# Prologue weight loading, bias add split by pair, and reordered attention loop and last-batch steps across all engines

A Trainium2 kernel in raw Bass, reviewed for correctness before it was run.

## The reference

~~~python
import numpy as np
import jax
import jax.numpy as jnp
def _softmax(x, axis=-1):
    return jax.nn.softmax(x, axis=axis)
def _gelu(x):
    return jax.nn.gelu(x, approximate=True)
def _silu(x):
    return jax.nn.silu(x)
def _sigmoid(x):
    return jax.nn.sigmoid(x)
def _layernorm(x, axis=-1, eps=1e-05):
    m = jnp.mean(x, axis=axis, keepdims=True)
    v = jnp.var(x, axis=axis, keepdims=True)
    return (x - m) / jnp.sqrt(v + eps)
def _scatter_add(tgt, idx, src, axis=0):
    return tgt.at[idx].add(src)
def _segment_sum(src, seg, n):
    return jax.ops.segment_sum(src, seg, n)
kernel_name = 'mk_lm_tower_d1_tok_ids1024_r4_9ceb83'
def setup_inputs(seed: int=0):
    np.random.seed(seed)
    _w = jnp.asarray
    def _rec_inputs():
        import jax
        import jax.numpy as jnp
        _rk = jax.random.key(seed)
        x = jax.random.randint(jax.random.fold_in(_rk, 1), (8, 512), 0, 12564, jnp.int32)
        return x
    x = _rec_inputs()
    def _L0_tok_setup():
        import jax, jax.numpy as jnp
        import numpy as np
        SCALING = 16.0 / 8.0
        key = jax.random.key(seed)
        k1, k2, k3, k4 = jax.random.split(key, 4)
        V, D, R = (50257, 256, 8)
        B, S = (8, 512)
        x = jax.random.randint(k1, (B, S), 0, V, dtype=jnp.int32)
        W = jax.random.normal(k2, (V, D), dtype=jnp.float32)
        lora_A = jax.random.normal(k3, (R, V), dtype=jnp.float32)
        lora_B = jax.random.normal(k4, (D, R), dtype=jnp.float32)
        return {'x': x, 'W': W, 'lora_A': lora_A, 'lora_B': lora_B}
    _L0_tok_all = _L0_tok_setup()
    _L0_tok_in = {k: v for k, v in _L0_tok_all.items() if k in ('W', 'lora_A', 'lora_B')}
    del _L0_tok_all
    def _L0_attn_setup():
        import jax, jax.numpy as jnp
        import numpy as np
        PI = float(np.pi)
        EPS = 1e-06
        key = jax.random.key(seed)
        k1, k2, k3, k4, k5 = jax.random.split(key, 5)
        B, T, D, H, Dh = (4, 1024, 256, 16, 64)
        def xavier(k, shape):
            fan_in, fan_out = (shape[-2], shape[-1])
            lim = float(np.sqrt(6.0 / (fan_in + fan_out)))
            return jax.random.uniform(k, shape, jnp.float32, -lim, lim)
        return {'query': jax.random.normal(k1, (B, T, D), jnp.float32), 'W_Q': xavier(k2, (H, D, 1)), 'W_K': xavier(k3, (H, D, 1)), 'W_V': xavier(k4, (H, D, Dh)), 'W_O': xavier(k5, (D, Dh, H))}
    _L0_attn_all = _L0_attn_setup()
    _L0_attn_in = {k: v for k, v in _L0_attn_all.items() if k in ('W_Q', 'W_K', 'W_V', 'W_O')}
    del _L0_attn_all
    def _L0_ffn_setup():
        import jax, jax.numpy as jnp
        import numpy as np
        ALPHA = 1.0
        key = jax.random.key(seed)
        ks = jax.random.split(key, 7)
        B, S, IN, OUT = (8, 2048, 256, 256)
        RANK, DDIM, UDIM = (4, 100, 50)
        return {'hidden_states': jax.random.normal(ks[0], (B, S, IN), dtype=jnp.float32), 'W': jax.random.normal(ks[1], (OUT, IN), dtype=jnp.float32) * 0.02, 'b': jax.random.normal(ks[2], (OUT,), dtype=jnp.float32) * 0.02, 'lora_down': jax.random.normal(ks[3], (RANK, DDIM), dtype=jnp.float32) * 0.1, 'lora_up': jax.random.normal(ks[4], (UDIM, RANK), dtype=jnp.float32) * 0.1, 'down_aux': jax.random.normal(ks[5], (DDIM, IN), dtype=jnp.float32) * 0.03, 'up_aux': jax.random.normal(ks[6], (OUT, UDIM), dtype=jnp.float32) * 0.03}
    _L0_ffn_all = _L0_ffn_setup()
    _L0_ffn_in = {k: v for k, v in _L0_ffn_all.items() if k in ('W', 'b', 'lora_down', 'lora_up', 'down_aux', 'up_aux')}
    del _L0_ffn_all
    return {'x': x, 'L0_tok_W': _L0_tok_in['W'], 'L0_tok_lora_A': _L0_tok_in['lora_A'], 'L0_tok_lora_B': _L0_tok_in['lora_B'], 'L0_attn_W_Q': _L0_attn_in['W_Q'], 'L0_attn_W_K': _L0_attn_in['W_K'], 'L0_attn_W_V': _L0_attn_in['W_V'], 'L0_attn_W_O': _L0_attn_in['W_O'], 'L0_ffn_W': _L0_ffn_in['W'], 'L0_ffn_b': _L0_ffn_in['b'], 'L0_ffn_lora_down': _L0_ffn_in['lora_down'], 'L0_ffn_lora_up': _L0_ffn_in['lora_up'], 'L0_ffn_down_aux': _L0_ffn_in['down_aux'], 'L0_ffn_up_aux': _L0_ffn_in['up_aux']}
def reference(x, L0_tok_W, L0_tok_lora_A, L0_tok_lora_B, L0_attn_W_Q, L0_attn_W_K, L0_attn_W_V, L0_attn_W_O, L0_ffn_W, L0_ffn_b, L0_ffn_lora_down, L0_ffn_lora_up, L0_ffn_down_aux, L0_ffn_up_aux):
    import jax
    import jax.numpy as jnp
    def _L0_tok_ref(x, W, lora_A, lora_B):
        import jax, jax.numpy as jnp
        import numpy as np
        SCALING = 16.0 / 8.0
        base = W[x]
        A_g = lora_A[:, x]
        delta = jnp.einsum('dr,rbs->bsd', lora_B, A_g) * SCALING
        return base + delta
    def _L0_attn_ref(query, W_Q, W_K, W_V, W_O):
        import jax, jax.numpy as jnp
        import numpy as np
        PI = float(np.pi)
        EPS = 1e-06
        q = jnp.einsum('btd,hdo->btho', query, W_Q)
        k = jnp.einsum('btd,hdo->btho', query, W_K)
        V = jnp.einsum('btd,hde->bthe', query, W_V)
        q = jnp.tanh(q) * (PI / 4)
        k = jnp.tanh(k) * (PI / 4)
        cos_k, sin_k = (jnp.cos(k), jnp.sin(k))
        cos_q, sin_q = (jnp.cos(q), jnp.sin(q))
        cos_KV = jnp.cumsum(cos_k * V, axis=1)
        sin_KV = jnp.cumsum(sin_k * V, axis=1)
        heads = cos_q * cos_KV + sin_q * sin_KV
        cos_K = jnp.cumsum(cos_k, axis=1)
        sin_K = jnp.cumsum(sin_k, axis=1)
        denom = cos_q * cos_K + sin_q * sin_K + EPS
        heads = heads / denom
        return jnp.einsum('deh,bthe->btd', W_O, heads)
    def _L0_ffn_ref(hidden_states, W, b, lora_down, lora_up, down_aux, up_aux):
        import jax, jax.numpy as jnp
        import numpy as np
        ALPHA = 1.0
        lilora_weight = up_aux @ (lora_up @ (lora_down @ down_aux))
        base = jnp.einsum('bsi,oi->bso', hidden_states, W) + b
        delta = jnp.einsum('bsi,oi->bso', hidden_states, lilora_weight)
        return base + ALPHA * delta
    h = _L0_tok_ref(x, L0_tok_W, L0_tok_lora_A, L0_tok_lora_B)
    h = h + _L0_attn_ref(_layernorm(h, axis=-1), L0_attn_W_Q, L0_attn_W_K, L0_attn_W_V, L0_attn_W_O)
    h = h + _L0_ffn_ref(_layernorm(h, axis=-1), L0_ffn_W, L0_ffn_b, L0_ffn_lora_down, L0_ffn_lora_up, L0_ffn_down_aux, L0_ffn_up_aux)
    return h
_drawn_inputs = setup_inputs
def setup_inputs(seed=0):
    import zlib
    import numpy as np
    out = dict(_drawn_inputs(seed))
    spreads = {}
    factors = {'L0_ffn_b': 178.407,
     'L0_ffn_lora_down': 8.0,
     'L0_ffn_lora_up': 8.0,
     'L0_ffn_down_aux': 8.0,
     'L0_ffn_up_aux': 8.0,
     'L0_ffn_W': 8.0}
    for name, (base, spread) in spreads.items():
        noise = np.random.default_rng([zlib.crc32(name.encode()), seed]).standard_normal(out[name].shape)
        drawn = base * np.exp(spread * noise) if base else spread * noise
        out[name] = jnp.asarray(drawn.astype(out[name].dtype))
    for name, factor in factors.items():
        out[name] = (out[name] * factor).astype(out[name].dtype)
    return out
~~~

## The kernel before

This version passed the check below.

Parts that the change does not touch are left out, as marked.

~~~python
from contextlib import ExitStack
import concourse.bass as bass
from concourse import mybir
F32 = mybir.dt.float32
F32R = mybir.dt.float32r
I32 = mybir.dt.int32
ALU = mybir.AluOpType
ACT = mybir.ActivationFunctionType
P = 128
BATCHES = 8
C = 4
T = C * P
D = 256
KD = D // P
H = 16
E = 64
HE = H * E
PAIRS = HE // P
G = 4
HG = H // G
FEAT = 2
R = 8
COPIES = 4
QKV = HE + 2 * H
THIRD = QKV // 3
VLAST = HE - 2 * THIRD
ROW = D + R
LN_EPS = 1e-5
DEN_EPS = 1e-6
LORA_SCALE = 16.0 / 8.0
QUARTER_PI = 3.141592653589793 / 4
FACTORS = 4
N_THIRDS = 3 * C
C_CAUSAL, C_ONES, C_IDENT = 0, P, 2 * P
C_LO_K, C_LO_Q, C_HEAD, C_HALFPI = 3 * P, 3 * P + 1, 3 * P + 2, 3 * P + 2 + HG
C_EPS, C_POWER = C_HALFPI + 1, C_HALFPI + 2
N_CONST = C_POWER + 1
AHEAD = [(0, 3), (1, 1), (1, 2), (1, 3), (2, 1), (2, 2), (2, 3), (3, 1), (3, 3)]
# ... lines 39 to 51 left out
def done(b, per, k):
    return b.times(per, k)
def done_parity(b, per, k):
    v = (b.fixed // 2) * per + k
    return v if b.reg is None else b.reg * per + v
def tower(nc, idx, table, wqkv, wo, wff, ld_t, lu_t, da, ua_t, lb_t, bias, consts, out):
    with ExitStack() as ctx:
        def sb(name, shape, dt=F32):
            return ctx.enter_context(nc.sbuf_tensor(name, shape, dt))
        def sem(name):
            return ctx.enter_context(nc.semaphore(name))
# ... lines 63 to 85 left out
        V = sb("V", [P, C, HE])
# ... lines 87 to 108 left out
        ps = ctx.enter_context(nc.psum_tensor("ps", [P, 8, 512], F32))
# ... lines 110 to 145 left out
        s_keep = sem("h1_kept")
        s_omm, s_h2, s_h2b, s_ffmm, s_out = (
            sem(n) for n in ("proj_mm", "h2_ready", "h2_bias_added", "ffn_mm", "out_ready"))
        s_stored = [sem(f"stored{i}") for i in range(2)]
        def iterations(eng, run):
            run(Batch(0), True, False)
# ... lines 152 to 159 left out
        def _(sp):
            for i in range(2):
                sp.sem_inc(s_stored[i], 16)
            sp.dma_start(idx_sb[:, :], idx).then_inc(s_idx, 16)
            for dst, src in ((raw_ld, ld_t), (raw_da, da), (raw_lu, lu_t), (raw_ua, ua_t)):
                sp.dma_start(dst[0:src.shape[0], 0:src.shape[1]], src).then_inc(s_factors, 16)
            sp.wait_ge(s_zero, 1)
            for c in range(COPIES):
                sp.dma_start(raw_lb[R * c:R * (c + 1), :], lb_t).then_inc(s_lb, 16)
            sp.dma_start(raw_ff, wff.rearrange("(k p) n -> p k n", p=P)).then_inc(s_ff, 16)
            sp.dma_start(bias_sb[:, :], bias.partition_broadcast(P)).then_inc(s_bias, 16)
            def store(b):
                sp.wait_ge(s_out, added(b, 2))
                rows = out[bass.ds(b.times(T), T), :].rearrange("(c p) n -> p c n", p=P)
                sp.dma_start(rows, outb[:, b.parity, :, :]).then_inc(s_stored[b.parity], 16)
            def run(b, first, last):
                if not first:
                    store(b + -1)
            iterations(sp, run)
            e = Batch(BATCHES - 1)
            for pair in range(2):
                sp.wait_ge(s_out, added(e, pair + 1))
                first_row = e.fixed * T + 2 * pair * P
                rows = out[first_row:first_row + 2 * P, :].rearrange("(c p) n -> p c n", p=P)
                sp.dma_start(rows, outb[:, e.parity, 2 * pair:2 * pair + 2, :]).then_inc(s_stored[e.parity], 16)
            for i in range(2):
                sp.wait_ge(s_stored[i], 16 * (BATCHES // 2 + 1 + i))
        @block.gpsimd
        def _(pool):
            def gather(b, fresh=False):
                if not fresh:
                    pool.wait_ge(s_h1, done(b + -2, 2, 2))
                nc.gpsimd.tensor_copy(idx_cur[:, b.parity, :], idx_sb[:, bass.ds(b.times(C), C)]).then_inc(s_idxc, 1)
                pool.wait_ge(s_idxc, done(b, 1, 1))
                nc.gpsimd.tensor_tensor(idx_seen[:, :], idx_cur[:, b.parity, :], idx_cur[:, b.parity, :], ALU.add)
                for c in range(C):
                    pool.indirect_dma_start(
                        out=emb[:, b.parity, c, :], out_offset=None, in_=table,
                        in_offset=bass.IndirectOffsetOnAxis(ap=idx_cur[:, b.parity, c:c + 1], axis=0),
                    ).then_inc(s_gather[b.parity], 16)
            def add_bias(b):
                pool.wait_ge(s_h2, done(b, 2, 2))
                pool.wait_ge(s_stored[b.parity], done_parity(b, 16, 16))
                nc.gpsimd.tensor_tensor(outb[:, b.parity, :, :], h2[:, :, :],
                                        bias_sb[:, :].unsqueeze(1).to_broadcast([P, C, D]),
                                        ALU.add).then_inc(s_h2b, 1)
            def norm_rstd(which, b, pair):
                pool.wait_ge(s_mv[which], done(b, 2, pair + 1))
                c = slice(2 * pair, 2 * pair + 2)
                cols = [cst[:, i:i + 1].to_broadcast([P, 2]) for i in (C_EPS, C_POWER)]
                nc.gpsimd.tensor_tensor(ln_ve[which][:, c], ln_mv[which][:, c, 1], cols[0],
                                        ALU.add).then_inc(s_ve[which], 1)
                pool.wait_ge(s_ve[which], done(b, 2, pair + 1))
                nc.gpsimd.tensor_tensor(ln_rstd[which][:, c], ln_ve[which][:, c], cols[1],
                                        ALU.pow).then_inc(s_rstd[which], 1)
            pool.wait_ge(s_idx, 16)
            b0 = Batch(0)
            gather(b0, fresh=True)
            for x in (k_group, q_group):
                last = nc.gpsimd.memset(x[:, :, :].bitcast(F32), 0.0)
            last.then_inc(s_gzero, 1)
            pool.wait_ge(s_bias, 16)
            pool.wait_ge(s_cst, 16)
            norm_rstd(0, b0, 0)
            norm_rstd(0, b0, 1)
            def run(b, first, last):
                prev, nxt = b + -1, b + 1
                if not last:
                    gather(nxt, fresh=first)
                if not last:
                    norm_rstd(0, nxt, 0)
                    norm_rstd(0, nxt, 1)
                if not first:
                    norm_rstd(1, prev, 0)
                    norm_rstd(1, prev, 1)
                    add_bias(prev)
            iterations(pool, run)
            e = Batch(BATCHES - 1)
            norm_rstd(1, e, 0)
            norm_rstd(1, e, 1)
            add_bias(e)
        @block.tensor
        def _(pe):
            def mm(*args, **kw):
                return nc.tensor.matmul(*args, skip_group_check=True, **kw)
            def split_mm(dst, lhs, rhs, slabs):
                n = 0
                for k in range(slabs):
                    for x, w in ((0, 0), (1, 0), (0, 1)):
                        last = mm(dst, lhs(x, k), rhs(w, k), start=(n == 0), stop=(n == 3 * slabs - 1))
# ... lines 250 to 282 left out
            def qkv(b, n):
                parts, w = (y1_hi, y1_lo), (wqkv_hi, wqkv_lo)
                c, j = third(b, n)
                if n == 0 or (c, third(b, n - 1)[0]) == (2, 1):
# ... lines 287 to 291 left out
                elif b.reg is not None or b.fixed > 0:
                    pe.wait_ge(s_h2, done(b + -2, 2, n + 1))
                split_mm(third_ps(n), lambda x, k: parts[x][:, k, c * P:(c + 1) * P],
                         lambda x, k: w[x][:, k, j * THIRD:(j + 1) * THIRD], KD).then_inc(s_vmm, 1)
            def out_proj(b, c, halves=(0, 1)):
                if b.reg is None and b.fixed == 0 and c == 0:
                    pe.wait_ge(s_wdone, 3)
                parts, w = (at_hi, at_lo), (wo_hi, wo_lo)
                dst = proj_ps[c // 2][:, c % 2, :]
                for half in halves:
                    pe.wait_ge(s_atlo, done(b, 2 * C, 2 * c + half + 1))
                    if c % 2 == 0 and half == 0:
                        if b.reg is not None or b.fixed < BATCHES - 1:
                            pe.wait_ge(s_vev, done(b + 1, N_THIRDS, N_THIRDS - 1 + c // 2))
                        else:
                            pe.wait_ge(s_h2, done(b + -1, 2, c // 2 + 1))
                    slabs = PAIRS // 2
                    for k in range(half * slabs, (half + 1) * slabs):
# ... lines 310 to 326 left out
            def turn_q(b):
                pe.wait_ge(s_qrep, done(b, 1, 1))
                turn(lambda c: q_rep[:, c, :]).then_inc(s_qtp, 1)
            def weights(b, c, g):
                n = c * G + g
                if n == 0:
# ... lines 333 to 336 left out
                mm(ps[:, 5 + n % 2, :].rearrange("p (h t) -> p h t", t=P), k_group[:, g, c * P:(c + 1) * P],
                   q_head[:, :, c * P:(c + 1) * P], start=True, stop=True).then_inc(s_wmm, 1)
            def cross(b, c, half):
                if c > 0:
                    pe.wait_ge(s_atlo, done(b, 2 * C, 2 * c - 1 + half))
                    if half == 0:
                        pe.wait_ge(s_st, done(b, C - 1, c))
# ... lines 344 to 348 left out
                elif b.reg is not None or b.fixed > 0:
                    pe.wait_ge(s_atlo, done(b + -1, 2 * C, 2 * C - 1 + half))
            def state(b, c):
                if c > 0:
                    pe.wait_ge(s_stm, done(b, C - 1, c))
# ... lines 354 to 357 left out
                last.then_inc(s_stmm, 1)
            def attend(b, c, g):
                pe.wait_ge(s_wts, done(b, C * G, c * G + g + 1))
                for h in range(g * HG, (g + 1) * HG):
# ... lines 362 to 366 left out
            def ffn(b, pair):
                parts, w = (y2_hi, y2_lo), (wff_hi, wff_lo)
                pe.wait_ge(s_ylo[1], done(b, 2, pair + 1))
                for i in range(2):
# ... lines 371 to 382 left out
            def do_lora(b, pair):
                with_misc(lora, b, pair, until=(s_h1, done(b, 2, pair + 1)))
            def do_turn_y(which, y, b, pair):
                with_misc(turn_y, which, y, b, pair, until=(s_ylo[which], done(b, 2, pair + 1)))
            def do_ffn(b, pair):
                with_misc(ffn, b, pair, until=(s_out, added(b, pair + 1)))
            with_misc(low_rank, until=(s_wff, 1))
            pe.wait_ge(s_cst, 16)
            b0 = Batch(0)
            do_turn_a(b0)
            pe.wait_ge(s_lbs, 1)
            for pair in range(2):
                do_lora(b0, pair)
            for pair in range(2):
                do_turn_y(0, y1, b0, pair)
            pe.wait_ge(s_wdone, 1)
            for n in range(C):
                qkv(b0, n)
            def between(b, c, g, first, last):
                prev, nxt = b + -1, b + 1
                if not last:
                    if (c, g) == (1, 0):
                        do_turn_y(0, y1, nxt, 1)
                    if (c, g) in AHEAD:
                        qkv(nxt, AHEAD.index((c, g)))
                if not first:
                    if (c, g) == (2, 0):
                        do_turn_y(1, y2, prev, 0)
                    if (c, g) == (2, 2):
                        do_turn_y(1, y2, prev, 1)
                    if (c, g) == (3, 0):
                        do_ffn(prev, 0)
                    if (c, g) == (3, 2):
                        do_ffn(prev, 1)
                if last:
                    if c > 0 and g == 3:
                        out_proj(b, c - 1)
                    if (c, g) == (3, 3):
                        do_turn_y(1, y2, b, 0)
            def run(b, first, last):
                prev, nxt = b + -1, b + 1
                def step(i):
                    if first:
                        qkv(b, C + i)
                    else:
                        out_proj(prev, i // 2, (i % 2,))
                if not first:
                    qkv(b, N_THIRDS - 3)
# ... lines 431 to 440 left out
                with_misc(k_sums, b, until=(s_prod, done(b, 1, 1)))
                step(2)
                with_misc(turn_k, b, until=(s_kmix, done(b, 1, 1)))
                step(3)
                with_misc(turn_q, b, until=(s_qmix, done(b, 1, 1)))
                step(4)
                step(5)
                if not last:
                    do_turn_y(0, y1, nxt, 0)
                step(6)
                if not last:
                    do_lora(nxt, 1)
                weights(b, 0, 0)
                weights(b, 0, 1)
                step(7)
                if first:
                    pe.wait_ge(s_vev, N_THIRDS)
                for c in range(C):
                    cross(b, c, 0)
                    for g in range(G):
                        if g < 2:
                            weights(b, c, g + 2)
                        elif c < C - 1:
                            weights(b, c + 1, g - 2)
                        attend(b, c, g)
                        if g == 1:
                            cross(b, c, 1)
                            if c < C - 1:
                                state(b, c)
                        between(b, c, g, first, last)
                if not last:
                    misc_read.clear()
            iterations(pe, run)
            e = Batch(BATCHES - 1)
            out_proj(e, C - 1)
            do_ffn(e, 0)
            do_turn_y(1, y2, e, 1)
            do_ffn(e, 1)
        @block.scalar
        def _(act):
            def copy(dst, src):
                return nc.scalar.activation(dst, src, ACT.Copy)
            def v_copy(b, n):
                act.wait_ge(s_vmm, done(b, N_THIRDS, n + 1))
                c, j = third(b, n)
                src = third_ps(n)
                if j < 2:
                    copy(V[:, c, j * THIRD:(j + 1) * THIRD], src).then_inc(s_vev, 1)
                else:
                    copy(V[:, c, 2 * THIRD:HE], src[:, 0:VLAST])
                    nc.scalar.activation(th[:, c, :], src[:, VLAST:THIRD], ACT.Tanh).then_inc(s_vev, 1)
            def features(b):
                th_whole = C if b.reg is None and b.fixed == 0 else N_THIRDS
                act.wait_ge(s_vev, done(b, N_THIRDS, th_whole))
                for f, ready, o in ((fk, s_fk, H), (fq, s_fq, 0)):
                    pairs = f[:, :, :].rearrange("p c (h f) -> p c h f", f=FEAT)
# ... lines 497 to 500 left out
            def hi_of_misc(turned, ready, mixed_before):
                act.wait_ge(*turned)
                if mixed_before is not None:
                    act.wait_ge(*mixed_before)
                copy(round_hi[:, :], misc).then_inc(ready, 1)
            def k_groups(b):
                act.wait_ge(s_kmix, done(b, 1, 1))
                act.wait_ge(s_gzero, 1)
                for g in range(G):
                    rows = slice(32 * g, 32 * (g + 1))
                    last = copy(k_group[rows, g, :], k_mix[rows, :])
                last.then_inc(s_kgrp, 1)
            def q_groups(b):
                act.wait_ge(s_qmix, done(b, 1, 1))
                for g in range(G):
                    rows = slice(32 * g, 32 * (g + 1))
                    last = copy(q_group[rows, g, :], q_mix[rows, :])
                last.then_inc(s_qgrp, 1)
            def keep(b, first):
                if not first:
                    act.wait_ge(s_h2b, done(b + -1, 1, 1))
                copy(h2[:, :, :], h1[:, b.parity, :, :]).then_inc(s_keep, 1)
            def y_hi(which, hi, b, pair):
                act.wait_ge(s_ytp[which], done(b, 2, pair + 1))
                copy(hi[:, :, 2 * pair * P:2 * (pair + 1) * P], misc.rearrange("p (k t) -> p k t", k=KD))\
                    .then_inc(s_yhi[which], 1)
            def state_hi(b, c):
                act.wait_ge(s_stm, done(b, C - 1, c + 1))
                copy(st_hi[:, :], st_mask[:, :, :].rearrange("p h e -> p (h e)")).then_inc(s_sthi, 1)
            def heads_hi(b, c, half):
                act.wait_ge(s_at, done(b, C * G, c * G + 2 * half + 2))
                i = slice(4 * half, 4 * half + 4)
                copy(at_hi[:, i, c, :], heads_ps[:, i, :]).then_inc(s_athi, 1)
            act.dma_start(cst[:, :], consts).then_inc(s_cst, 16)
            act.wait_ge(s_factors, 16 * FACTORS)
            act.dma_start(raw_qkv, wqkv.rearrange("(k p) n -> p k n", p=P)).then_inc(s_wqkv, 16)
            act.dma_start(raw_wo, wo.rearrange("(k p) n -> p k n", p=P)).then_inc(s_wo, 16)
            act.wait_ge(s_cst, 16)
            nc.scalar.activation(rden[:, 0:1], cst[:, 0:1], ACT.Silu)
            act.wait_ge(s_low, 1)
            copy(low1[0:4, :], misc[0:4, 0:D]).then_inc(s_lowc, 1)
            act.wait_ge(s_low, 2)
            copy(low2[0:50, :], misc[0:50, 0:D]).then_inc(s_lowc, 1)
            act.wait_ge(s_lb2, 1)
            copy(round_hi[:, 0:D], lb2).then_inc(s_lbhi, 1)
            act.wait_ge(s_wqkv, 16)
            copy(wqkv_hi[:, :, :], raw_qkv).then_inc(s_whi, 1)
            b0 = Batch(0)
            hi_of_misc((s_atp, 1), s_ahi, (s_lbs, 1))
            act.wait_ge(s_wo, 16)
            copy(wo_hi[:, :, :], raw_wo).then_inc(s_whi, 1)
            y_hi(0, y1_hi, b0, 0)
            y_hi(0, y1_hi, b0, 1)
            act.wait_ge(s_wdone, 1)
            for n in range(C):
                v_copy(b0, n)
            act.wait_ge(s_wff, 1)
            copy(wff_hi[:, :, :], raw_ff).then_inc(s_whi, 1)
            def run(b, first, last):
                prev, nxt = b + -1, b + 1
                def left(*steps):
                    if first:
                        for i in steps:
                            v_copy(b, C + i)
                if not first:
                    v_copy(b, N_THIRDS - 3)
                if not last:
                    hi_of_misc((s_atp, done(nxt, 1, 1)), s_ahi, None)
                if not first:
                    v_copy(b, N_THIRDS - 2)
                    v_copy(b, N_THIRDS - 1)
                features(b)
                left(0, 1, 2)
                hi_of_misc((s_ktp, done(b, 1, 1)), s_khi, (s_ast, done(nxt if not last else b, 1, 1)))
                left(3)
                hi_of_misc((s_qtp, done(b, 1, 1)), s_qhi, (s_kmix, done(b, 1, 1)))
                left(4)
                k_groups(b)
                left(5)
                if not last:
                    y_hi(0, y1_hi, nxt, 0)
                left(6)
                q_groups(b)
                left(7)
                for c in range(C):
                    def ahead(*groups):
                        if not last:
                            for n, place in enumerate(AHEAD):
                                if place[0] == c and place[1] in groups:
                                    v_copy(nxt, n)
                    if c == 1 and not last:
                        y_hi(0, y1_hi, nxt, 1)
                    if c == 2 and not first:
                        y_hi(1, y2_hi, prev, 0)
                    heads_hi(b, c, 0)
                    if c < C - 1:
                        state_hi(b, c)
                    ahead(1, 2)
                    if c == 2 and not first:
                        y_hi(1, y2_hi, prev, 1)
                    if c == 2 and last:
                        keep(b, first)
                    heads_hi(b, c, 1)
                    ahead(3)
                    if c == 2 and not last:
                        keep(b, first)
                if last:
                    y_hi(1, y2_hi, b, 0)
            iterations(act, run)
            y_hi(1, y2_hi, Batch(BATCHES - 1), 1)
        @block.vector
        def _(dve):
            tt = nc.vector.tensor_tensor
            def stack(dst, hi, whole, lo_rows):
                return nc.vector.scalar_tensor_tensor(dst, hi.bitcast(F32), lo_rows, whole, ALU.mult, ALU.add)
            def a_copies(b):
                dve.wait_ge(s_gather[b.parity], done_parity(b, 16 * C, 16 * C))
                nc.vector.tensor_copy(
                    a_rep[:, :, 0:COPIES * R].rearrange("p c (n r) -> p c n r", r=R),
                    emb[:, b.parity, :, D:ROW].unsqueeze(2).to_broadcast([P, C, COPIES, R])).then_inc(s_arep, 1)
            def a_to_stack(b):
                dve.wait_ge(s_ahi, done(b, 1, 1))
                stack(a_stack[:, :], round_hi[:, :], misc, lo_k).then_inc(s_ast, 1)
            def add_lora(b, pair):
                dve.wait_ge(s_lora, done(b, 2, pair + 1))
                if b.reg is not None or b.fixed >= 2:
                    dve.wait_ge(s_keep, done(b + -2, 1, 1))
                tt(h1[:, b.parity, 2 * pair:2 * pair + 2, :], emb[:, b.parity, 2 * pair:2 * pair + 2, 0:D],
                   misc_pair, ALU.add).then_inc(s_h1, 1)
            def norm_stats(which, x, ready, b, pair):
                dve.wait_ge(*ready)
                tiles = range(2 * pair, 2 * pair + 2)
# ... lines 633 to 639 left out
                last.then_inc(s_mv[which], 1)
            def norm_apply(which, x, y, b, pair):
                dve.wait_ge(s_rstd[which], done(b, 2, pair + 1))
                for c in range(2 * pair, 2 * pair + 2):
                    last = nc.vector.tensor_scalar(y[:, c, :], x[:, c, :], ln_mv[which][:, c, 0:1],
                                                   ln_rstd[which][:, c:c + 1], ALU.subtract, ALU.mult)
                last.then_inc(s_y[which], 1)
            def y_lo(which, hi, lo, b, pair):
                dve.wait_ge(s_yhi[which], done(b, 2, pair + 1))
                t = slice(2 * pair * P, 2 * (pair + 1) * P)
                tt(lo[:, :, t], misc.rearrange("p (k t) -> p k t", k=KD), hi[:, :, t].bitcast(F32),
                   ALU.subtract).then_inc(s_ylo[which], 1)
            def k_copies(b):
                dve.wait_ge(s_fk, done(b, 1, 1))
                nc.vector.tensor_copy(
                    k_rep[:, :, :].rearrange("p c (g n x) -> p (c g) n x", g=G, n=COPIES),
                    fk[:, :, :].rearrange("p c (g x) -> p (c g) x", g=G).unsqueeze(2)
                    .to_broadcast([P, C * G, COPIES, HG * FEAT])).then_inc(s_krep, 1)
            def q_over_den(b):
                dve.wait_ge(s_fq, done(b, 1, 1))
                dve.wait_ge(s_cumk, done(b, 1, 1))
                flat = lambda x: x[:, :, :].rearrange("p c n -> p (c n)")
                tt(flat(prod), flat(fq), misc[:, 0:C * H * FEAT], ALU.mult).then_inc(s_prod, 1)
                dve.wait_ge(s_prod, done(b, 1, 1))
                pairs = flat(prod).rearrange("p (n f) -> p n f", f=FEAT)
# ... lines 665 to 669 left out
                tt(flat(fqn).rearrange("p (n f) -> p n f", f=FEAT), flat(fq).rearrange("p (n f) -> p n f", f=FEAT),
                   rden[:, :].unsqueeze(2).to_broadcast([P, C * H, FEAT]), ALU.mult).then_inc(s_fqn, 1)
                dve.wait_ge(s_fqn, done(b, 1, 1))
                nc.vector.tensor_copy(
                    q_rep[:, :, :].rearrange("p c (g n x) -> p (c g) n x", g=G, n=COPIES),
                    fqn[:, :, :].rearrange("p c (g x) -> p (c g) x", g=G).unsqueeze(2)
                    .to_broadcast([P, C * G, COPIES, HG * FEAT])).then_inc(s_qrep, 1)
            def k_to_mix(b, first):
                dve.wait_ge(s_khi, done(b, 1, 1))
# ... lines 679 to 692 left out
            def add_attention(b, pair):
                dve.wait_ge(s_omm, done(b, 2, pair + 1))
                dve.wait_ge(s_keep, done(b, 1, 1))
                h = h2[:, 2 * pair:2 * pair + 2, :]
                tt(h, h, proj_ps[pair], ALU.add).then_inc(s_h2, 1)
            def mask(b, c, g):
                n = c * G + g
                dve.wait_ge(s_wmm, done(b, C * G, n + 1))
                if c >= 2:
                    dve.wait_ge(s_at, done(b, C * G, n - 2 * G + 1))
                tt(wts[:, c % 2, g * HG:(g + 1) * HG, :], ps[:, 5 + n % 2, :].rearrange("p (h t) -> p h t", t=P),
                   causal.unsqueeze(1).to_broadcast([P, HG, P]), ALU.mult).then_inc(s_wts, 1)
            def mask_state(b, c):
                dve.wait_ge(s_stmm, done(b, C - 1, c + 1))
                tt(st_mask[:, :, :], state_ps.rearrange("p (h e) -> p h e", e=E),
                   cst[:, C_HEAD:C_HEAD + HG].unsqueeze(2).to_broadcast([P, HG, E]), ALU.mult).then_inc(s_stm, 1)
            def state_to_stack(b, c):
                dve.wait_ge(s_sthi, done(b, C - 1, c + 1))
                stack(st[:, :], st_hi[:, :], st_mask[:, :, :].rearrange("p h e -> p (h e)"), lo_k).then_inc(s_st, 1)
            def heads_lo(b, c, half):
                dve.wait_ge(s_athi, done(b, 2 * C, 2 * c + half + 1))
                i = slice(4 * half, 4 * half + 4)
                tt(at_lo[:, i, c, :], heads_ps[:, i, :], at_hi[:, i, c, :].bitcast(F32), ALU.subtract)\
                    .then_inc(s_atlo, 1)
            def add_ffn(b, pair):
                dve.wait_ge(s_ffmm, done(b, 2, pair + 1))
                if pair == 0:
                    dve.wait_ge(s_h2b, done(b, 1, 1))
                o = outb[:, b.parity, 2 * pair:2 * pair + 2, :]
                tt(o, o, misc_pair, ALU.add).then_inc(s_out, 1)
            nc.vector.sem_inc(s_out, 2)
            nc.vector.memset(raw_lb, 0.0).then_inc(s_zero, 1)
            nc.vector.memset(a_rep[:, :, :], 0.0).then_inc(s_zero, 1)
            b0 = Batch(0)
            dve.wait_ge(s_lb, 16 * COPIES)
            nc.vector.tensor_scalar(lb2, raw_lb, LORA_SCALE, None, ALU.mult).then_inc(s_lb2, 1)
            dve.wait_ge(s_ff, 16)
            dve.wait_ge(s_low, 3)
            tt(raw_ff, raw_ff, misc_pair, ALU.add).then_inc(s_wff, 1)
            dve.wait_ge(s_cst, 16)
            dve.wait_ge(s_lbhi, 1)
            stack(lb_stack[:, :], round_hi[:, 0:D], lb2, lo_q).then_inc(s_lbs, 1)
            dve.wait_ge(s_zero, 2)
            a_copies(b0)
            a_to_stack(b0)
            def weight_lo(n, lo, whole, hi):
                dve.wait_ge(s_whi, n)
                tt(lo[:, :, :], whole, hi[:, :, :].bitcast(F32), ALU.subtract).then_inc(s_wdone, 1)
            for pair in range(2):
                add_lora(b0, pair)
                norm_stats(0, h1[:, 0, :, :], (s_h1, pair + 1), b0, pair)
            for pair in range(2):
                norm_apply(0, h1[:, 0, :, :], y1, b0, pair)
            y_lo(0, y1_hi, y1_lo, b0, 0)
            weight_lo(1, wqkv_lo, raw_qkv, wqkv_hi)
            y_lo(0, y1_hi, y1_lo, b0, 1)
            weight_lo(2, wo_lo, raw_wo, wo_hi)
            weight_lo(3, wff_lo, raw_ff, wff_hi)
            def run(b, first, last):
                prev, nxt = b + -1, b + 1
                x1 = h1[:, nxt.parity, :, :]
                def stats(which, pair):
                    if which == 0 and not last:
                        norm_stats(0, x1, (s_h1, done(nxt, 2, pair + 1)), nxt, pair)
                    if which == 1 and not first:
                        norm_stats(1, h2, (s_h2, done(prev, 2, pair + 1)), prev, pair)
                def apply(which, pair):
                    if which == 0 and not last:
                        norm_apply(0, x1, y1, nxt, pair)
                    if which == 1 and not first:
                        norm_apply(1, h2, y2, prev, pair)
                def lo(which, pair):
                    if which == 0 and not last:
                        y_lo(0, y1_hi, y1_lo, nxt, pair)
                    if which == 1 and not first:
                        y_lo(1, y2_hi, y2_lo, prev, pair)
                if not last:
                    a_copies(nxt)
                    a_to_stack(nxt)
                k_copies(b)
                if not last:
                    add_lora(nxt, 0)
                stats(0, 0)
                q_over_den(b)
                k_to_mix(b, first)
                apply(0, 0)
                if not first:
                    add_attention(prev, 0)
                q_to_mix(b, first)
                q_heads(b)
                lo(0, 0)
                if not last:
                    add_lora(nxt, 1)
                mask(b, 0, 0)
                mask(b, 0, 1)
                stats(0, 1)
                for c in range(C):
                    mask(b, c, 2)
                    if c == 0 and not first:
                        add_attention(prev, 1)
                    mask(b, c, 3)
                    if c < C - 1:
                        mask_state(b, c)
                    if c == 1:
                        lo(0, 1)
                    if c == 2:
                        lo(1, 0)
                    if c == 3 and not first:
                        add_ffn(prev, 0)
                    heads_lo(b, c, 0)
                    if c < C - 1:
                        state_to_stack(b, c)
                        if c == 2:
                            apply(1, 1)
                        mask(b, c + 1, 0)
                        if c == 0:
                            apply(0, 1)
                        mask(b, c + 1, 1)
                    if c == 2:
                        lo(1, 1)
                    if c == 3 and not first:
                        add_ffn(prev, 1)
                    if c == 3 and last:
                        add_attention(b, 0)
                        norm_stats(1, h2, (s_h2, done(b, 2, 1)), b, 0)
                    heads_lo(b, c, 1)
                    if c == 0:
                        stats(1, 0)
                        stats(1, 1)
                    if c == 1:
                        apply(1, 0)
                    if c == 3 and last:
                        norm_apply(1, h2, y2, b, 0)
                if last:
                    y_lo(1, y2_hi, y2_lo, b, 0)
            iterations(dve, run)
            e = Batch(BATCHES - 1)
            add_attention(e, 1)
            norm_stats(1, h2, (s_h2, done(e, 2, 2)), e, 1)
            norm_apply(1, h2, y2, e, 1)
            add_ffn(e, 0)
            y_lo(1, y2_hi, y2_lo, e, 1)
            add_ffn(e, 1)
def constants():
# ... lines 837 to 841 left out
    a[:, C_IDENT:C_IDENT + P] = np.eye(P)
    copy = row // (HG * FEAT) % COPIES
    a[:, C_LO_K] = -1.0 * (copy >= 2)
    a[:, C_LO_Q] = -1.0 * (copy % 2)
    for h in range(HG):
        a[:, C_HEAD + h] = row // FEAT % HG == h
# ... lines 848 to 851 left out
def kernel(x, L0_tok_W, L0_tok_lora_A, L0_tok_lora_B, L0_attn_W_Q, L0_attn_W_K, L0_attn_W_V, L0_attn_W_O,
# ... lines 853 to 856 left out
    layout = {
        "idx": np.asarray(x).reshape(BATCHES * C, P).T,
        "table": np.concatenate([np.asarray(L0_tok_W), np.asarray(L0_tok_lora_A).T], axis=1),
        "wqkv": np.concatenate([np.asarray(L0_attn_W_V).transpose(1, 0, 2).reshape(D, HE),
                                np.asarray(L0_attn_W_Q)[:, :, 0].T, np.asarray(L0_attn_W_K)[:, :, 0].T], axis=1),
        "wo": np.asarray(L0_attn_W_O).transpose(2, 1, 0).reshape(HE, D),
        "wff": np.asarray(L0_ffn_W).T,
        "ld_t": np.asarray(L0_ffn_lora_down).T,
# ... lines 865 to 873 left out
    for name, a in layout.items():
        a = np.ascontiguousarray(a)
        arrays[f"in_{name}"] = a
        args.append(nc.dram_tensor(f"in_{name}", a.shape, mybir.dt.from_np(a.dtype), kind="ExternalInput").ap())
    args.append(nc.dram_tensor("out_h", (BATCHES * T, D), F32, kind="ExternalOutput").ap())
# ... lines 879 to 882 left out
~~~

## The change

The change shortens the start and the tail of the pipeline. The output-projection weights load behind the first gather, and they and the feed-forward weights are split into high and low parts inside batch 0. The bias add becomes one step per pair of row tiles, so the final batch can finish its first pair earlier. In the attention loop TensorE issues its weight matmuls in twos ahead of the attends. In the last batch the output projection goes half by half, and the previous batch's second y2 turn moves behind the chunk-2 heads.

~~~diff
--- before.py
+++ after.py
@@ -167,8 +167,10 @@
             for c in range(COPIES):
                 sp.dma_start(raw_lb[R * c:R * (c + 1), :], lb_t).then_inc(s_lb, 16)
             sp.dma_start(raw_ff, wff.rearrange("(k p) n -> p k n", p=P)).then_inc(s_ff, 16)
             sp.dma_start(bias_sb[:, :], bias.partition_broadcast(P)).then_inc(s_bias, 16)
+            sp.wait_ge(s_gather[0], 16 * C)
+            sp.dma_start(raw_wo, wo.rearrange("(k p) n -> p k n", p=P)).then_inc(s_wo, 16)
             def store(b):
                 sp.wait_ge(s_out, added(b, 2))
                 rows = out[bass.ds(b.times(T), T), :].rearrange("(c p) n -> p c n", p=P)
                 sp.dma_start(rows, outb[:, b.parity, :, :]).then_inc(s_stored[b.parity], 16)
@@ -196,13 +198,15 @@
                     pool.indirect_dma_start(
                         out=emb[:, b.parity, c, :], out_offset=None, in_=table,
                         in_offset=bass.IndirectOffsetOnAxis(ap=idx_cur[:, b.parity, c:c + 1], axis=0),
                     ).then_inc(s_gather[b.parity], 16)
-            def add_bias(b):
-                pool.wait_ge(s_h2, done(b, 2, 2))
-                pool.wait_ge(s_stored[b.parity], done_parity(b, 16, 16))
-                nc.gpsimd.tensor_tensor(outb[:, b.parity, :, :], h2[:, :, :],
-                                        bias_sb[:, :].unsqueeze(1).to_broadcast([P, C, D]),
+            def add_bias(b, pair):
+                pool.wait_ge(s_h2, done(b, 2, pair + 1))
+                if pair == 0:
+                    pool.wait_ge(s_stored[b.parity], done_parity(b, 16, 16))
+                c = slice(2 * pair, 2 * pair + 2)
+                nc.gpsimd.tensor_tensor(outb[:, b.parity, c, :], h2[:, c, :],
+                                        bias_sb[:, :].unsqueeze(1).to_broadcast([P, 2, D]),
                                         ALU.add).then_inc(s_h2b, 1)
             def norm_rstd(which, b, pair):
                 pool.wait_ge(s_mv[which], done(b, 2, pair + 1))
                 c = slice(2 * pair, 2 * pair + 2)
@@ -231,14 +235,15 @@
                     norm_rstd(0, nxt, 1)
                 if not first:
                     norm_rstd(1, prev, 0)
                     norm_rstd(1, prev, 1)
-                    add_bias(prev)
+                    add_bias(prev, 0)
+                    add_bias(prev, 1)
             iterations(pool, run)
             e = Batch(BATCHES - 1)
-            norm_rstd(1, e, 0)
-            norm_rstd(1, e, 1)
-            add_bias(e)
+            for pair in range(2):
+                norm_rstd(1, e, pair)
+                add_bias(e, pair)
         @block.tensor
         def _(pe):
             def mm(*args, **kw):
                 return nc.tensor.matmul(*args, skip_group_check=True, **kw)
@@ -407,17 +412,19 @@
                         qkv(nxt, AHEAD.index((c, g)))
                 if not first:
                     if (c, g) == (2, 0):
                         do_turn_y(1, y2, prev, 0)
-                    if (c, g) == (2, 2):
+                    if (c, g) == (2, 2) and not last:
                         do_turn_y(1, y2, prev, 1)
                     if (c, g) == (3, 0):
                         do_ffn(prev, 0)
                     if (c, g) == (3, 2):
                         do_ffn(prev, 1)
                 if last:
-                    if c > 0 and g == 3:
-                        out_proj(b, c - 1)
+                    if c > 0 and g % 2 == 1:
+                        out_proj(b, c - 1, (g // 2,))
+                    if (c, g) == (2, 3):
+                        do_turn_y(1, y2, prev, 1)
                     if (c, g) == (3, 3):
                         do_turn_y(1, y2, b, 0)
             def run(b, first, last):
                 prev, nxt = b + -1, b + 1
@@ -446,29 +453,30 @@
                 step(4)
                 step(5)
                 if not last:
                     do_turn_y(0, y1, nxt, 0)
-                step(6)
-                if not last:
-                    do_lora(nxt, 1)
                 weights(b, 0, 0)
                 weights(b, 0, 1)
+                step(6)
+                if not last:
+                    do_lora(nxt, 1)
                 step(7)
                 if first:
                     pe.wait_ge(s_vev, N_THIRDS)
                 for c in range(C):
-                    cross(b, c, 0)
-                    for g in range(G):
-                        if g < 2:
-                            weights(b, c, g + 2)
-                        elif c < C - 1:
-                            weights(b, c + 1, g - 2)
-                        attend(b, c, g)
-                        if g == 1:
-                            cross(b, c, 1)
-                            if c < C - 1:
-                                state(b, c)
-                        between(b, c, g, first, last)
+                    for half in range(2):
+                        cross(b, c, half)
+                        for i in range(2):
+                            if half == 0:
+                                weights(b, c, 2 + i)
+                            elif c < C - 1:
+                                weights(b, c + 1, i)
+                        between(b, c, 2 * half, first, last)
+                        for g in (2 * half, 2 * half + 1):
+                            attend(b, c, g)
+                        if half == 0 and c < C - 1:
+                            state(b, c)
+                        between(b, c, 2 * half + 1, first, last)
                 if not last:
                     misc_read.clear()
             iterations(pe, run)
             e = Batch(BATCHES - 1)
@@ -517,9 +525,9 @@
                     last = copy(q_group[rows, g, :], q_mix[rows, :])
                 last.then_inc(s_qgrp, 1)
             def keep(b, first):
                 if not first:
-                    act.wait_ge(s_h2b, done(b + -1, 1, 1))
+                    act.wait_ge(s_h2b, done(b + -1, 2, 2))
                 copy(h2[:, :, :], h1[:, b.parity, :, :]).then_inc(s_keep, 1)
             def y_hi(which, hi, b, pair):
                 act.wait_ge(s_ytp[which], done(b, 2, pair + 1))
                 copy(hi[:, :, 2 * pair * P:2 * (pair + 1) * P], misc.rearrange("p (k t) -> p k t", k=KD))\
@@ -533,9 +541,8 @@
                 copy(at_hi[:, i, c, :], heads_ps[:, i, :]).then_inc(s_athi, 1)
             act.dma_start(cst[:, :], consts).then_inc(s_cst, 16)
             act.wait_ge(s_factors, 16 * FACTORS)
             act.dma_start(raw_qkv, wqkv.rearrange("(k p) n -> p k n", p=P)).then_inc(s_wqkv, 16)
-            act.dma_start(raw_wo, wo.rearrange("(k p) n -> p k n", p=P)).then_inc(s_wo, 16)
             act.wait_ge(s_cst, 16)
             nc.scalar.activation(rden[:, 0:1], cst[:, 0:1], ACT.Silu)
             act.wait_ge(s_low, 1)
             copy(low1[0:4, :], misc[0:4, 0:D]).then_inc(s_lowc, 1)
@@ -546,17 +553,13 @@
             act.wait_ge(s_wqkv, 16)
             copy(wqkv_hi[:, :, :], raw_qkv).then_inc(s_whi, 1)
             b0 = Batch(0)
             hi_of_misc((s_atp, 1), s_ahi, (s_lbs, 1))
-            act.wait_ge(s_wo, 16)
-            copy(wo_hi[:, :, :], raw_wo).then_inc(s_whi, 1)
             y_hi(0, y1_hi, b0, 0)
             y_hi(0, y1_hi, b0, 1)
             act.wait_ge(s_wdone, 1)
             for n in range(C):
                 v_copy(b0, n)
-            act.wait_ge(s_wff, 1)
-            copy(wff_hi[:, :, :], raw_ff).then_inc(s_whi, 1)
             def run(b, first, last):
                 prev, nxt = b + -1, b + 1
                 def left(*steps):
                     if first:
@@ -573,13 +576,15 @@
                 left(0, 1, 2)
                 hi_of_misc((s_ktp, done(b, 1, 1)), s_khi, (s_ast, done(nxt if not last else b, 1, 1)))
                 left(3)
                 hi_of_misc((s_qtp, done(b, 1, 1)), s_qhi, (s_kmix, done(b, 1, 1)))
-                left(4)
-                k_groups(b)
-                left(5)
+                left(4, 5)
+                if not first:
+                    k_groups(b)
                 if not last:
                     y_hi(0, y1_hi, nxt, 0)
+                if first:
+                    k_groups(b)
                 left(6)
                 q_groups(b)
                 left(7)
                 for c in range(C):
@@ -595,14 +600,21 @@
                     heads_hi(b, c, 0)
                     if c < C - 1:
                         state_hi(b, c)
                     ahead(1, 2)
-                    if c == 2 and not first:
+                    if c == 2 and not first and not last:
                         y_hi(1, y2_hi, prev, 1)
                     if c == 2 and last:
                         keep(b, first)
                     heads_hi(b, c, 1)
                     ahead(3)
+                    if c == 2 and last:
+                        y_hi(1, y2_hi, prev, 1)
+                    if c == 1 and first:
+                        act.wait_ge(s_wo, 16)
+                        copy(wo_hi[:, :, :], raw_wo).then_inc(s_whi, 1)
+                        act.wait_ge(s_wff, 1)
+                        copy(wff_hi[:, :, :], raw_ff).then_inc(s_whi, 1)
                     if c == 2 and not last:
                         keep(b, first)
                 if last:
                     y_hi(1, y2_hi, b, 0)
@@ -715,10 +727,9 @@
                 tt(at_lo[:, i, c, :], heads_ps[:, i, :], at_hi[:, i, c, :].bitcast(F32), ALU.subtract)\
                     .then_inc(s_atlo, 1)
             def add_ffn(b, pair):
                 dve.wait_ge(s_ffmm, done(b, 2, pair + 1))
-                if pair == 0:
-                    dve.wait_ge(s_h2b, done(b, 1, 1))
+                dve.wait_ge(s_h2b, done(b, 2, pair + 1))
                 o = outb[:, b.parity, 2 * pair:2 * pair + 2, :]
                 tt(o, o, misc_pair, ALU.add).then_inc(s_out, 1)
             nc.vector.sem_inc(s_out, 2)
             nc.vector.memset(raw_lb, 0.0).then_inc(s_zero, 1)
@@ -731,24 +742,23 @@
             tt(raw_ff, raw_ff, misc_pair, ALU.add).then_inc(s_wff, 1)
             dve.wait_ge(s_cst, 16)
             dve.wait_ge(s_lbhi, 1)
             stack(lb_stack[:, :], round_hi[:, 0:D], lb2, lo_q).then_inc(s_lbs, 1)
+            def weight_lo(n, lo, whole, hi):
+                dve.wait_ge(s_whi, n)
+                tt(lo[:, :, :], whole, hi[:, :, :].bitcast(F32), ALU.subtract).then_inc(s_wdone, 1)
+            weight_lo(1, wqkv_lo, raw_qkv, wqkv_hi)
             dve.wait_ge(s_zero, 2)
             a_copies(b0)
             a_to_stack(b0)
-            def weight_lo(n, lo, whole, hi):
-                dve.wait_ge(s_whi, n)
-                tt(lo[:, :, :], whole, hi[:, :, :].bitcast(F32), ALU.subtract).then_inc(s_wdone, 1)
-            for pair in range(2):
-                add_lora(b0, pair)
-                norm_stats(0, h1[:, 0, :, :], (s_h1, pair + 1), b0, pair)
-            for pair in range(2):
-                norm_apply(0, h1[:, 0, :, :], y1, b0, pair)
+            add_lora(b0, 0)
+            norm_stats(0, h1[:, 0, :, :], (s_h1, 1), b0, 0)
+            add_lora(b0, 1)
+            norm_apply(0, h1[:, 0, :, :], y1, b0, 0)
+            norm_stats(0, h1[:, 0, :, :], (s_h1, 2), b0, 1)
             y_lo(0, y1_hi, y1_lo, b0, 0)
-            weight_lo(1, wqkv_lo, raw_qkv, wqkv_hi)
+            norm_apply(0, h1[:, 0, :, :], y1, b0, 1)
             y_lo(0, y1_hi, y1_lo, b0, 1)
-            weight_lo(2, wo_lo, raw_wo, wo_hi)
-            weight_lo(3, wff_lo, raw_ff, wff_hi)
             def run(b, first, last):
                 prev, nxt = b + -1, b + 1
                 x1 = h1[:, nxt.parity, :, :]
                 def stats(which, pair):
@@ -779,13 +789,13 @@
                 if not first:
                     add_attention(prev, 0)
                 q_to_mix(b, first)
                 q_heads(b)
-                lo(0, 0)
-                if not last:
-                    add_lora(nxt, 1)
                 mask(b, 0, 0)
                 mask(b, 0, 1)
+                lo(0, 0)
+                if not last:
+                    add_lora(nxt, 1)
                 stats(0, 1)
                 for c in range(C):
                     mask(b, c, 2)
                     if c == 0 and not first:
@@ -807,16 +817,21 @@
                         mask(b, c + 1, 0)
                         if c == 0:
                             apply(0, 1)
                         mask(b, c + 1, 1)
-                    if c == 2:
+                    if c == 2 and not last:
                         lo(1, 1)
                     if c == 3 and not first:
                         add_ffn(prev, 1)
                     if c == 3 and last:
                         add_attention(b, 0)
                         norm_stats(1, h2, (s_h2, done(b, 2, 1)), b, 0)
                     heads_lo(b, c, 1)
+                    if c == 2 and last:
+                        lo(1, 1)
+                    if c == 2 and first:
+                        weight_lo(2, wo_lo, raw_wo, wo_hi)
+                        weight_lo(3, wff_lo, raw_ff, wff_hi)
                     if c == 0:
                         stats(1, 0)
                         stats(1, 1)
                     if c == 1:
~~~

## The check

The check is the build for the chip, then a run in the instruction-level simulator with its race detector on. The run must end, and the outputs must be finite and agree with the reference within bounds. The ways it can end:

A. it passes
B. a data race: two accesses to the same memory (SBUF, PSUM or DRAM) that nothing orders, a PSUM bank conflict among them
C. a semaphore race: a wait that different increments can meet, or an increment or clear that is not ordered with a wait and can change what the wait sees
D. deadlock or hang: instructions wait on each other for ever, whether the build finds the cycle, the simulator stops, or the run times out
E. NaN or inf turns up in an output or on the way
F. wrong values: finite, but they differ from the reference by more than the check allows
G. a read of memory that was never written or still holds another tile's data, or an access out of bounds
H. the build refuses the kernel: no space, an operand or instruction that the hardware rules do not allow, or a check of the builder such as low-precision accumulation
I. the chip stops the program with an error

## The review, before the run

**Least trusted: `h2` in the last batch.** `h2` is one buffer without parity. ScalarE writes it whole in `keep` (`copy(h2[:, :, :], h1[:, b.parity, :, :])`). VectorE reads the previous batch's values in `norm_apply(1, h2, y2, prev, pair)`, and GpSimd reads them in `add_bias`.

`keep` itself waits only for `s_h2b, done(b + -1, 2, 2)`, which covers the GpSimd reads. Nothing in GpSimd's chain depends on `norm_apply`: `norm_rstd` waits for `s_mv` and `add_bias` waits for `s_h2`.

The VectorE read of pair 1 used to be ordered indirectly. `y_hi(1, y2_hi, prev, 1)` stood before `keep`. It waits for `s_ytp[1]`, which follows TensorE's turn of y2, which must follow `s_y[1]` from `apply(1, 1)`.

For batches 1 to 6 that order remains: `y_hi` for pair 1 runs before `heads_hi(b, c, 1)`, and `keep` comes after. For the last batch the change excludes it (`not first and not last`) and puts it after `ahead(3)`. `if c == 2 and last: keep(b, first)` stays in front of `heads_hi(b, c, 1)`.

Trace of batch 7, c = 2:
- ScalarE runs `y_hi(1, .., prev, 0)`, `heads_hi(2, 0)`, `state_hi(2)`, then `keep(7)`.
- Those waits prove only `apply(1, 0)`, attends (2,0) and (2,1), and `mask_state(2)`.
- VectorE runs `mask_state(2)`, `lo(1, 0)`, `heads_lo(2, 0)`, `state_to_stack(2)`, then `apply(1, 1)`, which reads `h2[:, 2:4]` of batch 6.
- `state_to_stack(2)` itself waits for `state_hi(2)`, the ScalarE step just before `keep`.

So the write and the read are unordered and fall close together in time. If the write wins, batch 6's second pair is normalised from batch 7's `h1`.

**Bias split.** `s_h2b` now rises twice per batch. `keep` uses `done(.., 2, 2)` and `add_ffn` uses `done(b, 2, pair + 1)`, so the counts match. The `s_stored` wait at pair 0 also covers pair 1 on the same engine. Safe.

**Weight splits.** `s_whi` rises in the order qkv, wo, wff (1, 2, 3), and `weight_lo(1..3)` waits in that order. ScalarE makes the last two at c = 1 and VectorE consumes them at c = 2. `out_proj` of batch 0 comes only in the next run. No cycle.

`raw_wo` and `raw_ff` now live into batch 0. Their allocation is not shown, so an alias with a buffer used early in batch 0 would be another race.

**SP's wait on `s_gather[0]` ≥ 64.** Batch 2's increments can come only after VectorE has seen batch 0's full 64 (`s_h1`), so no other set of increments can satisfy it first.

**V reuse.** `between(b, c, 2 * half)` now precedes the attends of that half. The moved entries (1,2) and (2,2) are thirds 2 and 5 of the next batch. They belong to chunks 0 and 1, whose attends and states are already issued. Entries with g = 1 or 3 still follow their attends. Safe.

**Deadlock in the loop.** Weights (c,2) and (c,3) need masks (c,0) and (c,1), which VectorE does in the previous step. `state` before `cross(.., 1)` needs only the first two attends. `lo(1, 1)` in the last run follows `heads_lo(2, 1)`, matching the turn at (2,3). `do_lora(nxt, 1)` waits for `lo(0, 0)`, which follows masks (0,0) and (0,1), and their weights are issued before `step(6)`. No cycle found.

One doubt is in batch 0: `weights(b, 0, 0)` now precedes `step(6)`, while ScalarE does `left(6)` before `q_groups`. If the hidden waits of `weights` include `s_qgrp`, that is a cycle. Its matmul reads `k_group` and `q_head`, not `q_group`, so probably not.

**Last-batch projection.** Halves wait for `s_atlo` 1 to 6 in turn and for `s_h2` of batch 6 before reusing each bank. Safe.

**Numerics, shapes.** Arithmetic is unchanged. The bias broadcast `[P, 2, D]` matches the slice `c`.

Chances: A 0.08, B 0.74, C 0.02, D 0.09, E 0.01, F 0.04, G 0.01, H 0.01, I 0.00.

Forecast: B

## The result

The version failed with a data race.

~~~text
RaceCondition: Single-core race (core 0)
WRITE(st) without proper synchronization with prior op READ(st) which is PE instruction #179, but this WRITE is only synchronized with PE instructions through #170.
Prior Instruction I-555 :  PE Matmult out=[dt.float32@ps_set+768:[[4096, 128], [1, 128]]] in=[dt.float32r@q_group_set+1664:[[2048, 128], [1, 128]], dt.float32r@st_set:[[256, 128], [1, 128]]] start_tensor_calc=False stop_tensor_calc=False tile_size=(128, 128) tile_position=(0, 0) 
Current Instruction I-2896 : DVE TensorScalarPtr wait:S[state_hi_ready]>=2 out=[dt.float32r@st_set:[[256, 128], [1, 256]]] in=[dt.float32@st_hi_set:[[256, 128], [1, 256]], dt.float32@cst_set+384:[[393, 128], [1, 1]], dt.float32@st_mask_set:[[256, 128], [1, 256]]] op0=AluOpType.mult reverse0=False op1=AluOpType.add reverse1=False apply_transpose=False is_tensor_scalar_addr=False is_scalar_tensor_tensor=True is_tensor_tensor_scan=False negate_second_output=False  update:S[state_ready]++1
~~~

## The repair

A later version passed the same check. Against the failing version:

~~~diff
--- before.py
+++ after.py
@@ -457,30 +457,32 @@
                 weights(b, 0, 0)
                 weights(b, 0, 1)
                 step(6)
                 if not last:
                     do_lora(nxt, 1)
                 step(7)
                 if first:
                     pe.wait_ge(s_vev, N_THIRDS)
                 for c in range(C):
+                    cross(b, c, 0)
                     for half in range(2):
-                        cross(b, c, half)
                         for i in range(2):
                             if half == 0:
                                 weights(b, c, 2 + i)
                             elif c < C - 1:
                                 weights(b, c + 1, i)
                         between(b, c, 2 * half, first, last)
                         for g in (2 * half, 2 * half + 1):
                             attend(b, c, g)
-                        if half == 0 and c < C - 1:
-                            state(b, c)
+                        if half == 0:
+                            cross(b, c, 1)
+                            if c < C - 1:
+                                state(b, c)
                         between(b, c, 2 * half + 1, first, last)
                 if not last:
                     misc_read.clear()
             iterations(pe, run)
             e = Batch(BATCHES - 1)
             out_proj(e, C - 1)
             do_ffn(e, 0)
             do_turn_y(1, y2, e, 1)
             do_ffn(e, 1)
@@ -521,18 +523,19 @@
             def q_groups(b):
                 act.wait_ge(s_qmix, done(b, 1, 1))
                 for g in range(G):
                     rows = slice(32 * g, 32 * (g + 1))
                     last = copy(q_group[rows, g, :], q_mix[rows, :])
                 last.then_inc(s_qgrp, 1)
             def keep(b, first):
                 if not first:
                     act.wait_ge(s_h2b, done(b + -1, 2, 2))
+                    act.wait_ge(s_y[1], done(b + -1, 2, 2))
                 copy(h2[:, :, :], h1[:, b.parity, :, :]).then_inc(s_keep, 1)
             def y_hi(which, hi, b, pair):
                 act.wait_ge(s_ytp[which], done(b, 2, pair + 1))
                 copy(hi[:, :, 2 * pair * P:2 * (pair + 1) * P], misc.rearrange("p (k t) -> p k t", k=KD))\
                     .then_inc(s_yhi[which], 1)
             def state_hi(b, c):
                 act.wait_ge(s_stm, done(b, C - 1, c + 1))
                 copy(st_hi[:, :], st_mask[:, :, :].rearrange("p h e -> p (h e)")).then_inc(s_sthi, 1)
             def heads_hi(b, c, half):
~~~

## Which parts matter

Each of these was run through the same check:

- only the part of the repair at lines 466 to 467 (from `for half in range(2):`) of the failing version: failed with a data race ("RaceCondition: Single-core race (core 0) / READ(h2) without proper synchronization with prior op WRITE(h2) which is Activation instruction #379, but this READ is only synchronized with Activation instructions through #378. / Prior Instruction I-2683 : ACT Activation wait:S[h2_bias_added]>=14 out=[dt.float32@h2_set:[[1024, 128], [1, 1024]]] in=[dt.float32@h1_set+1024:[[2048, 128], [1, 1024]], 0, 1, 0] func=ActivationFunctionType.Copy  update:S[h1_kept]++1")
- only the part of the repair at lines 476 to 477 (from `if half == 0 and c < C - 1:`) of the failing version: failed with a data race, as before
- only the part of the repair at lines 530 to 530 (from `copy(h2[:, :, :], h1[:, b.parity, :, :]).then_inc(s_keep, 1)`) of the failing version: failed with a data race, as before
- the repair without its part at lines 466 to 467 (from `for half in range(2):`) of the failing version: failed with a data race, as before
- the repair without its part at lines 476 to 477 (from `if half == 0 and c < C - 1:`) of the failing version: gave wrong values ("output 0 (8, 512, 256): relative error 2.145e-01 (under 2e-2 is asked for); farthest at (2, 257, 93): -61.15235900878906 for 188.3777313232422")
- the repair without its part at lines 530 to 530 (from `copy(h2[:, :, :], h1[:, b.parity, :, :]).then_inc(s_keep, 1)`) of the failing version: failed with a data race ("RaceCondition: Single-core race (core 0) / READ(h2) without proper synchronization with prior op WRITE(h2) which is Activation instruction #379, but this READ is only synchronized with Activation instructions through #378. / Prior Instruction I-2752 : ACT Activation wait:S[h2_bias_added]>=14 out=[dt.float32@h2_set:[[1024, 128], [1, 1024]]] in=[dt.float32@h1_set+1024:[[2048, 128], [1, 1024]], 0, 1, 0] func=ActivationFunctionType.Copy  update:S[h1_kept]++1")

## Why

The fault is the new place of `cross(b, c, 1)` in TensorE's chunk loop. Before the change the order within a chunk was `cross(b, c, 0)`, two attends, `cross(b, c, 1)`, `state(b, c)`. After it, `cross(b, c, half)` opens each half, while `state(b, c)` still closes half 0. The chunk's second cross is therefore issued after `state(b, c)`.

Both crosses read `st`, the state left by the chunk before. VectorE rewrites that one buffer in `state_to_stack(b, c)`. Its chain from TensorE is:
- `state(b, c)` raises `s_stmm`;
- `mask_state` waits for that and raises `s_stm`;
- `state_hi` on ScalarE waits for that and raises `s_sthi`;
- `state_to_stack` waits for `s_sthi` and writes `st`.

No link in it says that the reads of `st` are over. The protection came only from TensorE's program order: `cross(b, c, 1)` stood before the `state(b, c)` that starts the chain. The move took it away.

The numbers fit.
- `S[state_hi_ready]>=2` is `done(b, C - 1, c + 1)` for batch 0, c = 1.
- The `q_group` offset 1664 is 3 * 512 + 128, so group 3, chunk 1. The `ps` offset 768 is 6 * 128, so pair 6, in half 1. The reader is `cross(b0, 1, 1)`.
- VectorE has seen TensorE only as far as `state(b0, 1)`, which should be #170. `between(b, 1, 1)` then issues `qkv(nxt, 1)`, 3 * KD = 6 matmuls, and pairs 4, 5 and 6 of the cross reach #179. This count is inferred, since the body of `cross` is left out.

Chunk 0 is not reported; the guards `if c > 0` fit its having no earlier state to read.

The repair restores `cross(b, c, 0)` ahead of the halves, and `cross(b, c, 1)` after the first two attends and before `state(b, c)`. The chain through `s_stmm` again covers every read of `st`. That is a cure.

The two edits are one move. With only the edit at 476 to 477, or without the one at 466 to 467, the late cross remains and the race is as before. With the repair minus 476 to 477, the second half's cross is never issued, and the values come out wrong. That result belongs to the cut, not to the failing version.

There was a second, independent race. With the two `st` edits and without the new wait in `keep`, the check reports a READ of `h2` against ScalarE's `keep`, whose wait is `S[h2_bias_added]>=14`. That is 6 * 2 + 2, so the `keep` of batch 7. The reader is synchronised through #378 and the write is #379. In that batch `state_hi(b, 2)` stands directly before `keep`, and `state_to_stack` waits for it. The reader is then most likely `apply(1, 1)` of batch 6; its line is not printed.

The line `act.wait_ge(s_y[1], done(b + -1, 2, 2))` makes `keep` wait until `norm_apply` has finished both pairs. This also cures. In batches 1 to 6 `y_hi` for pair 1 already gave that order. Alone the line leaves the `st` race.

The bias split, the weight loading, the paired weights and the prologue order stay in the version that passes, so none of them is a fault there. No run shows how often either race would change values.

## On a chip

Yes, it could do harm: the Trainium skill's architecture overview says that engines run as independent processors and that unsynchronised access to the same memory is a real hazard. By the code, if VectorE wins, heads 8 to 15 of a chunk attend to a state that already holds that chunk's own keys, future positions included. No run shows which side would win on a chip.

## The review in hindsight

The letter was right, but the race that fails first was not the one named. The `h2` race in batch 7 is real: the run without the `keep` wait reports a READ of `h2` against that write, and its #378 against #379 fits `state_hi(2)` as the ScalarE step just before the write.

The first failure was passed over at "`state` before `cross(.., 1)` needs only the first two attends." The swap was seen there, but judged only for deadlock. The review never listed `st` as a buffer with a writer and readers, although its own rule for `h2` was exactly that.

The visible code was enough to infer it, though the matmuls of `cross` are left out. In the printed lines `cross` waits for `s_st` at half 0 only, which points to both halves using the same `st`. `state_to_stack(b, c)` waits only for `s_sthi`, which leads back to `state(b, c)`. With `cross(b, c, 1)` now after `state(b, c)`, nothing orders its read before that write. The other printed wait in `cross`, on `s_atlo`, concerns the chunk before and gives no such order.

## What to carry to other kernels

When instructions change places within one engine's stream, list each buffer they read or write and, for each read, find the next writer. Then follow that writer's semaphore chain back to the increment of the reading engine, because, where the two are on different engines, every earlier read there must be finished by that increment or be covered by another wait or an explicit drain along the chain or of the writer. A reorder that cannot deadlock may still have removed the only ordering, since program order often protects a buffer that no wait names. After one race is found, go on: here two independent races stood in the same change, and each needed its own repair.
